# A change to a kernel

A Trainium2 kernel in raw Bass. Each change is traced through the code before it is run; then its result is given, and at the end why.

## The inputs

From the reference program:

~~~python
kernel_name = 'mk_decoder_postln_d2_seqx_r8_c8c1a5'
~~~

The reference program's inputs, by name, type and shape:

~~~text
x: float32 [8, 128, 128]
ctx_768: float32 [8, 120, 96]
L0_attn_W_qkv: float32 [768, 128]
L0_attn_W_proj: float32 [128, 256]
L0_attn_lambda_q1: float32 [8]
L0_attn_lambda_q2: float32 [8]
L0_attn_lambda_k1: float32 [8]
L0_attn_lambda_k2: float32 [8]
L0_xattn_Wq: float32 [128, 128]
L0_xattn_bq: float32 [128]
L0_xattn_Wk: float32 [96, 128]
L0_xattn_bk: float32 [128]
L0_xattn_Wv: float32 [96, 128]
L0_xattn_bv: float32 [128]
L0_ffn_router_w: float32 [128, 8]
L0_ffn_w1: float32 [8, 128, 512]
L0_ffn_w2: float32 [8, 512, 128]
L1_attn_Wqkv: float32 [16, 128, 24]
L1_attn_bqkv: float32 [16, 24]
L1_attn_Wout: float32 [128, 128]
L1_attn_bout: float32 [128]
L1_xattn_w_q: float32 [128, 1024]
L1_xattn_w_kv: float32 [96, 2048]
L1_xattn_w_out: float32 [1024, 128]
L1_xattn_b_out: float32 [128]
L1_ffn_router_w: float32 [128, 16]
L1_ffn_router_b: float32 [16]
L1_ffn_w1: float32 [16, 128, 256]
L1_ffn_b1: float32 [16, 256]
L1_ffn_w2: float32 [16, 256, 128]
L1_ffn_b2: float32 [16, 128]
~~~

## The kernel

This version passes the check below. Parts that the changes do not touch are left out, as marked.

~~~python
from contextlib import ExitStack
import numpy as np
import concourse.bass as bass
from concourse import mybir
F32 = mybir.dt.float32
BF16 = mybir.dt.bfloat16
F32R = mybir.dt.float32r
I32 = mybir.dt.int32
ALU = mybir.AluOpType
ACT = mybir.ActivationFunctionType
AX = mybir.AxisListType
P = 128
B = 8
T = B * P
HALF = T // 2
L = 120
CD = 96
NH = 16
HD = 8
XD = 64
PAIRS = NH // 2
E0 = 8
F0 = 512 // P
E1 = 16
TOPK = 4
F1 = 256 // P
PARTS = 3
QUAD = 32
PIECES = 2
HEAD_BITS = -4096
EPS = 1e-5
RING = 8
LOADS = 3
LEAD = (6, 4, 2, 5, 4)
AHEAD_KEYS = 6
FIRST_KEYS = 2
BIG = -1e30
BANK_M0, BANK_M1, BANK_S, BANK_T, BANK_O = 0, 1, 2, 4, 6
BANK_V, BANK_M = 6, 7
BANK_PART = (BANK_M0, BANK_M1, BANK_O, BANK_O + 1)
C_ID, C_TRI, C_COSQ, C_SINQ, C_COSK, C_SINK, C_CS, C_CT = (P * n for n in range(8))
C_IOTA = 8 * P
C_R8 = C_IOTA + T
C_R16 = C_R8 + B * E0
C_EOFF = C_R16 + B * E1
C_SLOT = C_EOFF + B * E0
C_ALL = C_SLOT + E0
C_PICK = C_ALL
C_HOST = C_PICK + 4 * P
def constant_table():
    t = np.zeros((P, C_HOST), np.float32)
    n = np.arange(P)
    t[:, C_ID:C_ID + P] = np.eye(P)
    t[:, C_TRI:C_TRI + P] = n[:, None] <= n[None, :]
    inv = (1.0 / np.float32(10000.0) ** (np.arange(0, 2 * HD, 2, dtype=np.float32) / np.float32(2 * HD)))
    angle = (n.astype(np.float32)[None, :] * inv.astype(np.float32)[:, None]).astype(np.float32)
    cos, sin = np.tile(np.cos(angle), (NH, 1)), np.tile(np.sin(angle), (NH, 1))
    scale = HD ** -0.5
    t[:, C_COSQ:C_COSQ + P], t[:, C_SINQ:C_SINQ + P] = cos * scale, sin * scale
    t[:, C_COSK:C_COSK + P], t[:, C_SINK:C_SINK + P] = cos, sin
    t[:, C_CS:C_CS + P] = np.where(n[None, :] > n[:, None], BIG, 0.0)
    t[:, C_CT:C_CT + P] = np.where(n[:, None] > n[None, :], BIG, 0.0)
    t[:, C_IOTA:C_IOTA + T] = np.arange(T)[None, :]
    t[:, C_R8:C_R8 + B * E0] = (np.arange(B * E0) % 8 != 0)[None, :]
    t[:, C_R16:C_R16 + B * E1] = (np.arange(B * E1) % E1 != 0)[None, :]
    t[:, C_EOFF:C_EOFF + B * E0] = (np.arange(B * E0) // B * P)[None, :]
    quadrant, of_head, of_batch = n // QUAD, n % 16 // 4, n % 4
    for k in range(4):
        t[:, C_PICK + k * P:C_PICK + (k + 1) * P] = ((of_head == quadrant) & (of_batch == k))[:, None]
    t[:, C_SLOT:C_SLOT + E0] = np.arange(E0)[None, :] * P + n[:, None]
    return t
class Turns:
    def __init__(self, count):
        order = [("s", v, h) for v in range(2) for h in range(2)]
        for n in range(count):
            order += [("t", n, 0), ("t", n, 1)]
            if n + 2 < count:
                order += [("s", n + 2, 0), ("s", n + 2, 1)]
        self.order, self.at = order, {use: p for p, use in enumerate(order)}
    def first_bank(self, kind, v, h):
        return 2 * (self.at[kind, v, h] % 3)
    def earlier(self, kind, v, h):
        p = self.at[kind, v, h]
        return self.order[p - 3] if p >= 3 else None
class Chain:
    def __init__(self, eng, sem):
        self.eng, self.sem, self.n = eng, sem, 0
    def __call__(self, ins):
        ins.then_inc(self.sem, 1)
        self.n = self.n + 1
    def wait(self):
        self.eng.wait_ge(self.sem, self.n)
    def enter(self, i, first, stride):
        self.entered, self.stride = self.n, stride
        self.n = (i - first) * stride + self.entered
    def leave(self, times):
        self.n = self.entered + times * self.stride
def decoder_kernel(nc, d, out):
    with ExitStack() as ctx:
        def sb(name, shape, dt=F32):
            return ctx.enter_context(nc.sbuf_tensor(name, shape, dt))
        def sem(name):
            return ctx.enter_context(nc.semaphore(name))
        ps = ctx.enter_context(nc.psum_tensor("ps", [P, 8, 512], F32))
        con = sb("con", [P, C_ALL])
        identb, trib, onesb, causS, causT = (sb(n, [P, P], BF16) for n in ("identb", "trib", "onesb", "causS", "causT"))
        one = sb("one", [P, 1])
        xres = sb("xres", [P, B, P])
        racc = sb("racc", [P, B, P])
        xT = sb("xT", [P, T])
        ctxT = sb("ctxT", [CD, B * L])
        wqk0 = sb("wqk0", [P, 4, P])
        wv0 = sb("wv0", [P, 2 * P])
        wproj0 = sb("wproj0", [P, 2, P])
        lamin = sb("lamin", [P, 4, HD])
        lams = sb("lams", [P, 8])
        wqB, wkB, wvB = sb("wqB", [P, P]), sb("wkB", [CD, P]), sb("wvB", [CD, P])
        bqB, bkB, bvB = sb("bqB", [P, 1]), sb("bkB", [P, 1]), sb("bvB", [P, P])
        rw0 = sb("rw0", [P, E0])
        with nc.sbuf_tensor("late", [P, 2, 4, HALF], F32R) as late:
            pass
        w1a = sb("w1a", [P, E0, F0 * P])
        w2a = sb("w2a", [P, E0, F0, P])
        before = w2a[:].rearrange("p e f n -> p (e f n)")
        kTB = before[:, 0:960].rearrange("p (a b) -> p a b", a=2)
        vB = before[:, 1024:1024 + B * 132].rearrange("p (b n) -> p b n", b=B)
        wqkD, wvD, woD = sb("wqkD", [P, 2, P]), sb("wvD", [P, P]), sb("woD", [P, P])
        bqkD, bvD, boD = sb("bqkD", [P, 2]), sb("bvD", [P, P]), sb("boD", [P, P])
        boE = sb("boE", [P, P])
        rw1, rb1, b2s = sb("rw1", [P, E1]), sb("rb1", [P, E1]), sb("b2s", [E1, P])
        with nc.sbuf_tensor("near", [P, 2, 4, HALF], F32R) as near:
            pass
        weightsE = sb("weightsE", [P, 2, 16, P])
        pick = sb("pick", [P, 4, P], F32R)
        probs = sb("probs", [P, 2, 16, P])
        outT = sb("outT", [P, 512])
# ... lines 137 to 151 left out
        def area(at, *shape, dt=F32, rows=P):
            n = int(np.prod(shape)) * (2 if dt == BF16 else 4) // 4
            a = arena[0:rows, at:at + n]
            if dt == BF16:
                a = a.bitcast(BF16)
            names = "abcd"[:len(shape)]
            return a.rearrange(f"p ({' '.join(names)}) -> p {' '.join(names)}",
                               **dict(zip(names[1:], shape[1:]))) if len(shape) > 1 else a
# ... lines 160 to 178 left out
        def keys_E(n, half):
            cols = slice(half * 480, (half + 1) * 480)
            if n < 4:
                return kA[:, n, cols]
            if n < AHEAD_KEYS:
                at = 2 * (n - 4) + half
                return kB[:, at] if at < 3 else wqk0[:].rearrange("p a b -> p (a b)")[:, 0:480]
            return kE[:, n - AHEAD_KEYS, cols]
# ... lines 187 to 189 left out
        def vE(n):
            if n < 4:
                return area(9216 + n * T, B, P, rows=L)
            return before[0:L, (n - 4) * T:(n - 3) * T].rearrange("p (b n) -> p b n", b=B)
# ... lines 194 to 199 left out
        ROW = 4 * HALF
        KEYS = PIECES * P * ROW
        stacks = nc.dram_tensor("stacks", [2 * KEYS], F32, kind="Internal")
        ident = con[:, C_ID:C_ID + P]
        fill = onesb[:].unsqueeze(1).to_broadcast([P, 4, P])
        def bank(n, k=1):
            return ps[:, n, :] if k == 1 else ps[:, n:n + k, :].rearrange("p a b -> p (a b)")
        def tiles(ap, n, w):
            return ap[:, 0:n * w].rearrange("p (a b) -> p a b", b=w)
        maxima_bank = bank(BANK_M)[:, 0:P]
        def pair_of(turns, kind, v, h):
            first = turns.first_bank(kind, v, h)
            return ps[:, first:first + 2, :].rearrange("p a (t n) -> p (a t) n", n=P)
        def place(v, count):
            return v // (count // 2), v % (count // 2) // 2, v % 2
        def over(ap, n):
            return ap.unsqueeze(1).to_broadcast([ap.shape[0], n, ap.shape[1]])
        def half_of(ap, half):
            return ap[:, 4 * half:4 * half + 4, :]
        def early(n, k):
            return isinstance(n, int) and n < k
        def late_head(n, count):
            return isinstance(n, int) and n >= count
        def along(ap, n):
            return ap.unsqueeze(2).to_broadcast([ap.shape[0], ap.shape[1], n])
# ... lines 225 to 230 left out
        class Heads:
            def __init__(self, n, turns):
# ... lines 233 to 243 left out
                self.mt = sem(n + "_mt")
                self.mc = sem(n + "_mc")
                self.st = sem(n + "_st")
                self.exp = sem(n + "_exp")
# ... lines 248 to 256 left out
        A, D = Heads("a", 0), Heads("d", NH // RING)
# ... lines 258 to 280 left out
            def load(dst, src, signal):
                sp.dma_start(dst, src).then_inc(signal, 16)
# ... lines 283 to 302 left out
            def load_stacks(a, v, count):
                c, m, half = place(v, count)
                at = 4 * HD * m * ROW + (2 * c + half) * HALF
                slot, signal = v % RING, a.stack[v % RING]
                sp.dma_start(keys_of[slot].bitcast(F32), bass.AP(stacks, KEYS + 4 * HD * m * ROW + at, [[ROW, 8 * HD], [0, 2], [1, HALF]])
                             ).then_inc(signal, 16)
                for p in range(PIECES):
                    sp.dma_start(queries_of[slot][p:P:2, :].bitcast(F32), bass.AP(stacks, p * P * ROW + at, [[ROW, 4 * HD], [0, 2], [1, HALF]])
                                 ).then_inc(signal, 16)
            def heads(a, first, count, total):
                for v in range(first, first + count):
                    if v >= RING:
                        sp.wait_ge(a.st, 2 * (v - RING + 1))
                    load_stacks(a, v, total)
            def keep_queries(c, p):
                sp.dma_start(bass.AP(stacks, p * P * ROW + c * T, [[ROW, P], [1, T]]), rope[:, 2 * c + 1 - p, :]).then_inc(A.kept, 16)
            def keep_keys(c, p):
                sp.dma_start(bass.AP(stacks, KEYS + p * ROW + c * T, [[2 * ROW, P], [1, T]]), rope[:, 4 + 2 * c + 1 - p, :]
                             ).then_inc(A.kept, 16)
# ... lines 322 to 358 left out
            def weights(pair, slot):
                sp.dma_start(wE[:, slot, :], d["wqE"][:, bass.ds(pair * P, P)]).then_inc(e_w[slot], 16)
# ... lines 361 to 370 left out
            def up_weights(e, slot):
                sp.dma_start(w1s[:, slot, :], d["w1b"][bass.ds(e, 1), :, :]).then_inc(g_w1[slot], 16)
                sp.dma_start(b1s[:, slot, :], d["b1"][bass.ds(e, 1), :, :]).then_inc(g_w1[slot], 16)
            def down_weights(e, slot):
                sp.dma_start(w2s[:, slot, :, :], d["w2b"][bass.ds(e, 1), :, :, :]).then_inc(g_w2[slot], 16)
# ... lines 376 to 392 left out
        def _(pool):
            for n, (tile, value) in enumerate((
                    (onesb[:], 1.0), (one[:], 1.0), (mhalf[:], -0.5), (vB[:, :, P:P + 1], 1.0), (vs[:], 0.0),
                    (vs[:, :, :, 16:17], 1.0))):
                nc.gpsimd.memset(tile, value).then_inc(fixed, 1)
                pool.wait_ge(fixed, n + 1)
            pch = Chain(pool, pchain)
            def sum_rotary(n, turn):
                pool.wait_ge(A.mul, turn)
                nc.gpsimd.tensor_tensor(rope[:, 2 * n, :], rope[:, 2 * n, :], rope[:, 2 * n + 1, :],
                                        ALU.subtract if n % 2 == 0 else ALU.add).then_inc(A.full, 1)
            def low_piece(a, n, turn):
                pool.wait_ge(a.hi, turn)
                nc.gpsimd.tensor_tensor(rope[:, 2 * n, :], rope[:, 2 * n, :], rope[:, 2 * n + 1, :], ALU.subtract
                                        ).then_inc(a.qlo, 1)
            def values(a, v, count):
                c, m, half = place(v, count)
                wide = 16 if a is A else 8
                at = 64 * m + (0 if a is A else 8 * c)
                tiles_of = vall[:, 4 * half:4 * half + 4, 64 * m:64 * m + 64].rearrange("p b (j d) -> p j b d", j=4)
                if a is D:
                    tiles_of = tiles_of[:, :, :, 8 * c:8 * c + 8]
                nc.gpsimd.tensor_copy(vs[:, v % 2, :, 0:wide].rearrange("p (j b) d -> p j b d", j=4), tiles_of).then_inc(a.vs, 1)
            def split_maxima(a, v):
                pool.wait_ge(a.mhi, v + 1)
                nc.gpsimd.tensor_tensor(mparts[:, v % 2, :, 16:32], over(negm[:, v % 2, :], 4), mparts[:, v % 2, :, 0:16],
                                        ALU.subtract).then_inc(a.msplit, 1)
            def add_outputs(v):
                c, m, half = place(v, NH)
                pool.wait_ge(A.div, v + 1)
                second = ot[:, half]
                pch(nc.gpsimd.tensor_tensor(second, second, along(lams[:, 5:6].to_broadcast([P, 16]), 16), ALU.mult))
                pch.wait()
                both = oall[:, 4 * half:4 * half + 4, 64 * m:64 * m + 64].rearrange("p b (j d) -> p j b d", j=4)
                nc.gpsimd.tensor_tensor(both, both, second.rearrange("p (j b) d -> p j b d", j=4), ALU.add).then_inc(A.norm, 1)
            def heads(a, count):
                pool.wait_ge(a.vall, 4 if a is A else 2)
                split_maxima(a, 0)
                split_maxima(a, 1)
                for n in range(count + 2):
# ... lines 433 to 436 left out
                    if n + 2 < count:
                        split_maxima(a, n + 2)
                    if a is A and n - 2 >= NH // 2:
                        add_outputs(n - 2)
            sum_rotary(0, 1)
            sum_rotary(1, 2)
            low_piece(A, 0, 2)
            sum_rotary(3, 4)
            low_piece(A, 1, 3)
            low_piece(A, 3, 4)
            def rsqrt(k, half):
                s = slice(4 * half, 4 * half + 4)
                pool.wait_ge(ln_var, 2 * k + half + 1)
                pch(nc.gpsimd.tensor_scalar(rstd[:, s], mv[:, s, 1], EPS, None, ALU.add))
                pch.wait()
                nc.gpsimd.tensor_tensor(rstd[:, s], rstd[:, s], mhalf[:, s], ALU.pow).then_inc(ln_rstd, 1)
            def add_bias(k, bias):
                pool.wait_ge(ln_xT, 2 * k)
                pool.wait_ge(ln_out, 2 * k)
                nc.gpsimd.tensor_tensor(xres[:], xres[:], over(bias[:], B), ALU.add).then_inc(resb, 1)
            heads(A, NH)
            rsqrt(0, 0)
            rsqrt(0, 1)
            pool.wait_ge(ld_x, 16 * 7)
            add_bias(1, bvB)
            rsqrt(1, 0)
            rsqrt(1, 1)
            pool.wait_ge(A.norm, NH // 2)
            nc.gpsimd.memset(vs[:, :, :, 8:9], 1.0).then_inc(fixed, 1)
            pool.wait_ge(fixed, 7)
            rsqrt(2, 0)
            rsqrt(2, 1)
            pool.wait_ge(ld_d, 16 * 11)
            add_bias(3, boD)
            low_piece(D, 0, 1)
            heads(D, PAIRS)
            rsqrt(3, 0)
            rsqrt(3, 1)
            add_bias(4, boE)
            def pair_norm(n, slot):
                for g in range(4):
                    pool.wait_ge(e_rz, n * 4 + g + 1)
                    weights = probs[:, slot, 4 * g:4 * g + 4, 0:L]
                    nc.gpsimd.tensor_tensor(weights, weights, along(rzE[:, slot, 4 * g:4 * g + 4], L), ALU.mult
                                            ).then_inc(e_norm, 1)
            with pool.Fori(0, PAIRS // 2) as i:
                for u in range(2):
                    pair_norm(i * 2 + u, u)
            rsqrt(4, 0)
            rsqrt(4, 1)
            rsqrt(5, 0)
            rsqrt(5, 1)
        @block.tensor
        def _(pe):
            mm = nc.tensor.matmul
            def keep_busy(count, at):
                for _ in range(count):
                    mm(bank(at), onesb[:], fill, start=True, stop=True)
            def free_banks(a, kind, n):
                for h in range(2):
                    old = a.use.earlier(kind, n, h)
                    if old is not None:
                        pe.wait_ge(a.max if old[0] == "s" else a.exp, 2 * old[1] + old[2] + 1)
            def head_banks(a, kind, n, causal, mask):
                free_banks(a, kind, n)
                banks = [bank(a.use.first_bank(kind, n, j // 2) + j % 2) for j in range(4)]
                if causal:
                    for o in banks:
                        mm(tiles(o, 4, P), identb[:], over(mask[:], 4), start=True, stop=False)
                return banks
            def scores(a, n, causal):
                q, k = queries_of[n % RING], keys_of[n % RING]
                banks = head_banks(a, "s", n, causal, causS)
                for b in range(4):
                    cols = slice(b * P, (b + 1) * P)
                    for j in range(4):
                        rows = slice(QUAD * j, QUAD * j + QUAD)
                        last = mm(banks[j][:, cols], q[rows, cols], k[rows, cols], start=not causal, stop=not causal or b == 3)
                        if b == 3 and j % 2 == 1:
                            last.then_inc(a.s, 1)
            def scores_t(a, n, causal):
                q, k = queries_of[n % RING], keys_of[n % RING]
                banks = head_banks(a, "t", n, causal, causT)
                pe.wait_ge(a.mc, n + 1)
                for b in range(4):
                    cols = slice(b * P, (b + 1) * P)
                    for j in range(4):
                        rows = slice(QUAD * j, QUAD * j + QUAD)
                        mm(banks[j][:, cols], k[rows, cols], q[rows, cols], start=not causal, stop=False)
                    for j in range(4):
                        rows = slice(QUAD * j, QUAD * j + QUAD)
                        last = mm(banks[j][:, cols], pick[rows, b, :], mT[rows, n % 2, :], start=False, stop=not causal or b == 3)
                        if b == 3 and j % 2 == 1:
                            last.then_inc(a.st, 1)
            def head_maxima(a, n):
                pe.wait_ge(a.msplit, n + 1)
                if n >= 1:
                    pe.wait_ge(a.mc, n)
                if n >= 3:
                    pe.wait_ge(a.div, n - 2)
                nc.tensor.transpose(maxima_bank, mparts[:, n % 2].rearrange("p a b -> p (a b)"), ident).then_inc(a.mt, 1)
            def head_values(a, n, part):
                if part == 0:
                    pe.wait_ge(a.vs, n + 1)
                    if n >= 1:
                        pe.wait_ge(a.ot, n)
                pe.wait_ge(a.exp, 2 * n + part + 1)
                for t in range(8 * part, 8 * part + 8):
                    j, k = divmod(t, 4)
                    last = mm(bank(BANK_V)[32 * k:32 * k + 32, j * P:(j + 1) * P], vs[:, n % 2, t, :], probs[:, n % 2, t, :],
                              start=True, stop=True)
                if part == 1:
                    last.then_inc(a.pv, 1)
            def head_token(a, n, count):
                pe.wait_ge(a.ot, n + 1)
                pe.wait_ge(a.mc, min(n + 3, count))
                if a is A and n + 2 > FIRST_KEYS:
                    pe.wait_ge(ka_copied, min(n + 2 - FIRST_KEYS, 2 * AHEAD_KEYS))
                if n >= 1:
                    pe.wait_ge(a.div, n)
                for k in range(4):
                    last = nc.tensor.transpose(bank(BANK_M)[:, k * P:(k + 1) * P], outT[:, k * P:(k + 1) * P], ident)
                last.then_inc(a.to, 1)
            def keys_ahead(n, pair, half):
                if pair == 0 and half == 0:
                    pe.wait_ge(ld_d, 16 * 11)
                pe.wait_ge(A.mc, n + 2)
                pe.wait_ge(A.div, n - 1)
                mm(bank(BANK_M)[:, 0:480], wkA[:, pair * P:(pair + 1) * P], ctxT[:, half * 480:(half + 1) * 480],
                   start=True, stop=True).then_inc(ka_made, 1)
            def heads(a, count, causal):
                def loaded(n):
                    pe.wait_ge(a.stack[n % RING], (a.turns + n // RING + 1) * 16 * LOADS)
                for n in range(2):
                    loaded(n)
                    scores(a, n, causal)
                    keep_busy(LEAD[n], BANK_V)
                head_maxima(a, 0)
                keep_busy(LEAD[2], BANK_V)
                for n in range(count + 2):
                    if n < count:
                        scores_t(a, n, causal)
                    if n == 0:
                        keep_busy(LEAD[3], BANK_V)
                    if n >= 2:
                        head_token(a, n - 2, count)
                    if 0 <= n - 1 < count:
                        head_values(a, n - 1, 0)
                    if n + 2 < count:
                        loaded(n + 2)
                        scores(a, n + 2, causal)
                    if n + 1 < count:
                        head_maxima(a, n + 1)
                    if n == 0:
                        keep_busy(LEAD[4], BANK_V)
                    if 0 <= n - 1 < count:
                        head_values(a, n - 1, 1)
                    if a is A and 0 <= n - FIRST_KEYS < 2 * AHEAD_KEYS:
                        keys_ahead(n, *divmod(n - FIRST_KEYS, 2))
            def finish(a, chunks, w):
                keep_busy(5, BANK_T)
                pe.wait_ge(a.norm, PAIRS)
                per = 4 // chunks
                banks = (BANK_S, BANK_S + 1, BANK_T, BANK_T + 1)
                for g in range(B // per):
                    for k in range(per):
                        for c in range(chunks):
                            o = bank(banks[g])[:, (k * chunks + c) * P:(k * chunks + c + 1) * P]
                            last = nc.tensor.transpose(o, oall[:, g * per + k, c * P:(c + 1) * P], ident)
                    last.then_inc(a.post, 1)
                for half in range(2):
                    pe.wait_ge(a.postc, (half + 1) * B // per // 2)
                    for k in range(4):
                        b = 4 * half + k
                        for c in range(chunks):
                            last = mm(bank(BANK_O + half)[:, k * P:(k + 1) * P], oT[:, b, c, :],
                                      w[:, c, :] if chunks == 2 else w[:],
                                      start=c == 0, stop=c == chunks - 1)
                    last.then_inc(a.y, 1)
            def to_feature_half(k, half, first=BANK_M0):
                pe.wait_ge(ln_out, 2 * k + half + 1)
                for j in range(4):
                    last = nc.tensor.transpose(bank(first + half)[:, j * P:(j + 1) * P], xres[:, 4 * half + j, :], ident)
                last.then_inc(ln_tp, 1)
            def to_feature(k):
                for half in range(2):
                    to_feature_half(k, half)
            pe.wait_ge(fixed, 1)
            keep_busy(9, BANK_M0)
            pe.wait_ge(ld_a, 32)
            for t in range(4):
                for half in range(2):
                    if t == 0 and half == 1:
                        pe.wait_ge(ld_h, 16)
                    last = mm(bank(2 * t + half), wqk0[:, t, :], xT[:, half * HALF:(half + 1) * HALF],
                              start=True, stop=True)
                last.then_inc(A.qk, 1)
            pe.wait_ge(ld_b, 16)
            pe.wait_ge(A.mul, 2)
            for g in range(4):
                for k in range(2):
                    b = 2 * g + k
                    last = mm(bank(g)[:, k * 256:(k + 1) * 256], xT[:, b * P:(b + 1) * P], wv0[:], start=True, stop=True)
                last.then_inc(A.vps, 1)
            pe.wait_ge(ld_x, 16 * 7)
            pe.wait_ge(A.mul, 4)
            for half in range(2):
                mm(bank(4 + half)[:, 0:480], wkB[:], ctxT[:, half * 480:(half + 1) * 480],
                   start=True, stop=True).then_inc(bkv, 1)
            for half in range(2):
                for k in range(4):
                    b = 4 * half + k
                    last = mm(bank(6 + half)[0:L, k * P:(k + 1) * P], ctxT[:, b * L:(b + 1) * L], wvB[:],
                              start=True, stop=True)
                last.then_inc(bkv, 1)
            pe.wait_ge(A.vall, 4)
            keep_busy(4, BANK_M0)
            pe.wait_ge(bkvc, 4)
            pe.wait_ge(fixed, 6)
            pe.wait_ge(tables, 5)
            heads(A, NH, causal=False)
            finish(A, 2, wproj0)
            keep_busy(10, BANK_T)
            to_feature(0)
            for half in range(2):
                pe.wait_ge(ln_xT, half + 1)
                mm(bank(BANK_S + half), wqB[:], xT[:, half * HALF:(half + 1) * HALF], start=True, stop=True).then_inc(b_q, 1)
            kb = before[:, 0:960]
            for half in range(2):
                pe.wait_ge(b_qc, half + 1)
                for k in range(4):
                    b = 4 * half + k
                    last = mm(bank(BANK_T + half)[:, k * L:(k + 1) * L], qB[:, b, :], kb[:, b * L:(b + 1) * L],
                              start=True, stop=True)
                last.then_inc(b_s, 1)
            for half in range(2):
                pe.wait_ge(b_exp, half + 1)
                for k in range(4):
                    last = nc.tensor.transpose(bank(BANK_S + half)[0:L, k * P:(k + 1) * P], probs[:, 0, 4 * half + k, 0:L],
                                               ident)
                last.then_inc(b_pt, 1)
            for g, (lo, hi) in enumerate(((0, 3), (3, 6), (6, 8))):
                o = bank((BANK_T, BANK_T + 1, BANK_O + 1)[g])
                pe.wait_ge(b_ptc, 1 if hi <= 4 else 2)
                for b in range(lo, hi):
                    last = mm(o[:, (b - lo) * 129:(b - lo + 1) * 129], probs[0:L, 1, b, :], vB[0:L, b, 0:129],
                              start=True, stop=True)
                last.then_inc(b_pv, 1)
            keep_busy(10, BANK_M1)
            to_feature(1)
            pe.wait_ge(ld_r, 16 * 2)
            for b in range(B):
                pe.wait_ge(ln_xT, 2 + b // 4 + 1)
                last = mm(bank(BANK_S)[:, b * E0:(b + 1) * E0], xT[:, b * P:(b + 1) * P], rw0[:], start=True, stop=True)
            last.then_inc(f_log, 1)
            keep_busy(4, BANK_M0)
            pe.wait_ge(f_one, 2)
            mm(bank(BANK_S + 1)[:, 0:B * E0], trib[:], smb[:, 0, :], start=True, stop=False)
            mm(bank(BANK_S + 1)[:, 0:B * E0], onesb[:], smb[:, 1, :], start=False, stop=True).then_inc(f_cnt, 1)
            pe.wait_ge(f_slot, 1)
            keep_busy(5, BANK_M0)
            pe.wait_ge(f_part, 2)
            pe.wait_ge(f_mid, 2)
            pe.wait_ge(f_hi, 2)
            for b in range(B):
                pe.wait_ge(f_sel, b + 1)
                for half in range(2):
                    for p in range(PARTS):
                        last = mm(bank(BANK_O + half), xpart[:, p, b, :], sel[:, b, half * HALF:(half + 1) * HALF],
                                  start=b == 0 and p == 0, stop=b == B - 1 and p == PARTS - 1)
                if b == B - 1:
                    last.then_inc(f_xin, 1)
            for b in range(B):
                last = mm(bank(BANK_T + b // 4)[:, b % 4 * P:(b % 4 + 1) * P],
                          sm[:, 9, b:b + 1].to_broadcast([P, P]), ident, start=True, stop=True)
                if b % 4 == 3:
                    last.then_inc(f_srow, 1)
            pe.wait_ge(ld_f, 16 * 2)
            for e in range(E0 + 1):
                if e < E0:
# ... lines 717 to 719 left out
                    for f in range(F0):
                        last = mm(bank(BANK_S + e % 2)[:, f * P:(f + 1) * P], w1a[:, e, f * P:(f + 1) * P],
                                  xin[:, e * P:(e + 1) * P], start=True, stop=True)
                    last.then_inc(f_up, 1)
                if e > 0:
# ... lines 725 to 731 left out
            for b in range(B):
                o = bank(BANK_T + b // 4)[:, b % 4 * P:(b % 4 + 1) * P]
                for e in range(E0):
                    if b == 0 and e % 2 == 0:
                        pe.wait_ge(f_epart, e // 2 + 1)
                    for p in range(PARTS):
                        last = mm(o, selT[:, e, b * P:(b + 1) * P], epart[:, p, e, :],
                                  start=e == 0 and p == 0, stop=e == E0 - 1 and p == PARTS - 1)
                if b % 4 == 3:
                    last.then_inc(f_y, 1)
            keep_busy(10, BANK_S)
            to_feature(2)
            def project_values(n, first):
                for half in range(2):
                    if 1 <= n < AHEAD_KEYS:
                        pe.wait_ge(e_vc, 2 * (n - 1) + half + 1)
                    for k in range(4):
                        b = 4 * half + k
                        last = mm(bank(first + half)[0:L, k * P:(k + 1) * P], ctxT[:, b * L:(b + 1) * L],
                                  wvA[:, n * P:(n + 1) * P], start=True, stop=True)
                    last.then_inc(e_v, 1)
            def project_late_keys(k):
                if k > 0:
                    pe.wait_ge(e_kc, 2 * k)
                for half in range(2):
                    mm(bank(BANK_T + half)[:, 0:480], wkL[:, k * P:(k + 1) * P], ctxT[:, half * 480:(half + 1) * 480],
                       start=True, stop=True).then_inc(e_k, 1)
            pe.wait_ge(f_r, 2)
            for t in range(2):
                for half in range(2):
                    pe.wait_ge(ln_xT, 4 + half + 1)
                    last = mm(bank(2 + 2 * t + half), wqkD[:, t, :], xT[:, half * HALF:(half + 1) * HALF],
                              start=True, stop=True)
                last.then_inc(D.qk, 1)
            for half in range(2):
                for k in range(4):
                    b = 4 * half + k
                    last = mm(bank(6 + half)[:, k * P:(k + 1) * P], xT[:, b * P:(b + 1) * P], wvD[:], start=True, stop=True)
                last.then_inc(D.vps, 1)
            pe.wait_ge(e_wv, 32)
# ... lines 772 to 775 left out
            pe.wait_ge(e_vc, 2 * AHEAD_KEYS)
            heads(D, PAIRS, causal=True)
            finish(D, 1, woD)
            def project_queries(n, slot):
                for half in range(2):
                    if n >= 2:
                        pe.wait_ge(e_oc, 2 * (n - 2) + half + 1)
                    mm(bank(BANK_O + half), wE[:, slot, :], xT[:, half * HALF:(half + 1) * HALF],
                       start=True, stop=True).then_inc(e_q, 1)
            def pair_scores(n, slot, half):
                first = (BANK_S, BANK_M0)[half]
# ... lines 787 to 789 left out
                for k in range(4):
                    b = 4 * half + k
                    for j in range(2):
                        rows = slice(XD * j, XD * j + XD)
                        last = mm(bank(first + j)[:, k * L:(k + 1) * L], qE[rows, slot, b, :],
                                  keys_E(n, half)[rows, k * L:(k + 1) * L], start=True, stop=True)
                        if k == 3:
                            last.then_inc(e_s, 1)
            def pair_weights(n, slot, g):
                pe.wait_ge(e_norm, n * 4 + g + 1)
                if n == 0:
                    pe.wait_ge(e_kc, 4)
                if not early(4 * n + g, 2):
                    pe.wait_ge(e_ptc, n * 4 + g - 1)
                for k in range(4):
                    last = nc.tensor.transpose(bank(BANK_T + g % 2)[0:L, k * P:(k + 1) * P],
                                               probs[:, slot, 4 * g + k, 0:L], ident)
                last.then_inc(e_pt, 1)
            def pair_values(n, slot):
                for half in range(2):
                    pe.wait_ge(e_ptc, n * 4 + 2 * half + 2)
                    if n >= 1:
                        pe.wait_ge(e_oc, n * 2 + half - 1)
                    for b in range(4 * half, 4 * half + 4):
                        for j in range(2):
                            last = mm(bank(BANK_O + half)[64 * j:64 * j + 64, b % 4 * P:(b % 4 + 1) * P],
                                      vE(n)[:, b, 64 * j:64 * j + 64], ptE[:, slot, 8 * half + 4 * j + b % 4, :], start=True, stop=True)
                    last.then_inc(e_pv, 1)
            def pair_step(n, slot, turn, last=False):
                if not last:
                    pe.wait_ge(e_w[1 - slot], (turn + slot) * 16)
                    project_queries(n + 1, 1 - slot)
                    if n == 0:
                        project_late_keys(1)
                    pair_scores(n + 1, 1 - slot, 0)
                    pair_scores(n + 1, 1 - slot, 1)
                for g in range(4):
                    pair_weights(n, slot, g)
                pair_values(n, slot)
            pe.wait_ge(D.y, 2)
            for n in range(AHEAD_KEYS, PAIRS):
                project_values(n, (BANK_S, BANK_T)[n - AHEAD_KEYS])
            keep_busy(3, BANK_M0)
            to_feature_half(3, 0)
            keep_busy(2, BANK_M0 + 1)
            to_feature_half(3, 1)
            pe.wait_ge(ln_xT, 8)
# ... lines 837 to 842 left out
            def project_out(at, half, blocks, pairs):
                for k in blocks:
                    b = 4 * half + k
                    for p in pairs:
                        last = mm(bank(at)[:, k * P:(k + 1) * P], otall[:, p, b * P:(b + 1) * P], woE[:, p, :],
                                  start=p == pairs[0], stop=p == pairs[-1])
                return last
            OLDER, NEWER = range(0, PAIRS - 2), range(PAIRS - 2, PAIRS)
# ... lines 851 to 870 left out
            def up_half(e, slot, turn, half):
                pe.wait_ge(g_w1[slot], turn * 32)
                for f in range(F1):
                    u = F1 * half + f
                    if early(e, 2) and e == 1:
                        pe.wait_ge(g_gelu, F1 * 2 * half + f + 1)
                    elif not early(e, 1):
                        pe.wait_ge(g_gelu, e * 4 + u - 3)
                    mm(bank(BANK_S + u), w1s[:, slot, f * P:(f + 1) * P], xT[:, half * HALF:(half + 1) * HALF],
                       start=True, stop=True).then_inc(g_up, 1)
            def up(e, slot, turn):
                for half in range(2):
                    up_half(e, slot, turn, half)
# ... lines 884 to 898 left out
            up_half(1, 1, 1, 0)
            keep_busy(4, BANK_T)
            to_feature_half(4, 1, BANK_O)
            pe.wait_ge(ln_xT, 8 + 2)
            up_half(0, 0, 1, 1)
            for b in range(B):
                last = mm(bank(BANK_O)[:, b * E1:(b + 1) * E1], xT[:, b * P:(b + 1) * P], rw1[:], start=True, stop=True)
            last.then_inc(g_log, 1)
            down(0, 0, 1, first=True)
            up_half(1, 1, 1, 1)
            pe.wait_ge(g_c, 1)
# ... lines 910 to 917 left out
            for half in range(2):
                for k in range(4):
                    b = 4 * half + k
                    last = mm(bank(BANK_O + half)[:, k * P:(k + 1) * P], oT[0:E1, b, 0, :], b2s[:], start=True, stop=True)
                last.then_inc(g_b2, 1)
            pe.wait_ge(g_acc, 2)
            down(1, 1, 1, first=True)
            with pe.Fori(1, E1 // 2 - 1) as i:
                for u in range(2):
# ... lines 927 to 932 left out
        def _(act):
            ach = Chain(act, achain)
            def fn(o, i, f, **kw):
                return nc.scalar.activation(o, i, f, **kw)
            def heads(a, count):
                def exponentials(n, h):
                    act.wait_ge(a.st, 2 * n + h + 1)
                    if h == 0 and n >= 2:
                        act.wait_ge(a.pv, n - 1)
                    fn(probs[:, n % 2, 8 * h:8 * h + 8, :], pair_of(a.use, "t", n, h), ACT.Exp).then_inc(a.exp, 1)
                def copy_maxima(n):
                    act.wait_ge(a.mt, n + 1)
                    fn(mT[:, n % 2, :], maxima_bank, ACT.Copy).then_inc(a.mc, 1)
                def copy_outputs(n):
                    act.wait_ge(a.pv, n + 1)
                    if n >= 1:
                        act.wait_ge(a.to, n)
                    fn(outT[:], bank(BANK_V), ACT.Copy).then_inc(a.ot, 1)
                copy_maxima(0)
                for n in range(count + 1):
# ... lines 953 to 957 left out
                    if n >= 1:
                        copy_outputs(n - 1)
                    if a is A and 0 <= n - FIRST_KEYS < 2 * AHEAD_KEYS:
                        i = n - FIRST_KEYS
                        if i == 0:
                            act.wait_ge(A.kept, 16 * 8)
                        act.wait_ge(ka_made, i + 1)
                        fn(keys_E(i // 2, i % 2), bank(BANK_M)[:, 0:480], ACT.Copy
                           ).then_inc(ka_copied, 1)
            def finish(a, chunks):
                per = 4 // chunks
                banks = (BANK_S, BANK_S + 1, BANK_T, BANK_T + 1)
                for g in range(B // per):
                    act.wait_ge(a.post, g + 1)
                    o = oT[:, g * per:(g + 1) * per, 0:chunks, :]
                    fn(o, bank(banks[g]).rearrange("p (a b c) -> p a b c", b=chunks, c=P), ACT.Copy).then_inc(a.postc, 1)
            def feature_copy(k, half, first=BANK_M0):
                act.wait_ge(ln_tp, 2 * k + half + 1)
                fn(xT[:, half * HALF:(half + 1) * HALF], bank(first + half), ACT.Copy).then_inc(ln_xT, 1)
            def feature_copies(k):
                for half in range(2):
                    feature_copy(k, half)
            def table_of(f):
                ach(fn(lams[:, 7:8], one[:], f))
                ach.wait()
# ... lines 983 to 985 left out
            def values(g):
                act.wait_ge(A.vps, g + 1)
                fn(vall[:, 2 * g:2 * g + 2, :], bank(g).rearrange("p (a b) -> p a b", a=2), ACT.Copy).then_inc(A.vall, 1)
# ... lines 989 to 998 left out
            for half in range(2):
                act.wait_ge(bkv, 2 + half + 1)
                fn(vB[0:L, 4 * half:4 * half + 4, 0:P], tiles(bank(6 + half)[0:L, :], 4, P), ACT.Copy).then_inc(bkvc, 1)
            heads(A, NH)
            finish(A, 2)
# ... lines 1004 to 1008 left out
            for half in range(2):
                act.wait_ge(b_pt, half + 1)
                fn(probs[0:L, 1, 4 * half:4 * half + 4, :], tiles(bank(BANK_S + half)[0:L, :], 4, P), ACT.Copy).then_inc(b_ptc, 1)
            for half in range(2):
                act.wait_ge(ln_out, 2 + half + 1)
# ... lines 1014 to 1027 left out
            def hi_part(q):
                act.wait_ge(f_dn, 2 * q + 2)
                fn(epart[:, 0, 2 * q:2 * q + 2, :], tiles(bank(BANK_PART[q]), 2, P), ACT.Copy).then_inc(f_ehi, 1)
            def mid_part(q):
                act.wait_ge(f_erest, q + 1)
                fn(epart[:, 1, 2 * q:2 * q + 2, :], eout[:, 2 * q:2 * q + 2, :], ACT.Copy).then_inc(f_emid, 1)
# ... lines 1034 to 1047 left out
            def copy_values(n, first):
                for half in range(2):
                    act.wait_ge(e_v, n * 2 + half + 1)
                    fn(vE(n)[:, 4 * half:4 * half + 4, :], tiles(bank(first + half)[0:L, :], 4, P),
                       ACT.Copy).then_inc(e_vc, 1)
            for n in range(AHEAD_KEYS):
# ... lines 1054 to 1056 left out
            def copy_queries(n, slot):
                for half in range(2):
                    act.wait_ge(e_q, n * 2 + half + 1)
                    if n >= 2:
                        act.wait_ge(e_s, 4 * (n - 2) + 2 * half + 2)
                    fn(qE[:, slot, 4 * half:4 * half + 4, :], tiles(bank(BANK_O + half), 4, P),
                       ACT.Copy, scale=XD ** -0.5).then_inc(e_qa, 1)
            def copy_late_keys(k):
                for half in range(2):
                    act.wait_ge(e_k, 2 * k + half + 1)
                    fn(keys_E(AHEAD_KEYS + k, half), bank(BANK_T + half)[:, 0:480], ACT.Copy).then_inc(e_kc, 1)
            def pair_exps(n, slot, g):
                act.wait_ge(e_sub, n * 4 + g + 1)
                tile = probs[:, slot, 4 * g:4 * g + 4, 0:L]
                fn(tile, tile, ACT.Exp).then_inc(e_exp, 1)
            def pair_weights(n, slot, g):
                act.wait_ge(e_pt, n * 4 + g + 1)
                if g == 0 and not early(n, 2):
                    act.wait_ge(e_pv, 2 * (n - 1))
                fn(ptE[:, slot, 4 * g:4 * g + 4, :], tiles(bank(BANK_T + g % 2)[0:L, :], 4, P), ACT.Copy).then_inc(e_ptc, 1)
            def pair_outputs(n, half):
                act.wait_ge(e_pv, n * 2 + half + 1)
                fn(otall[:, n, half * HALF:(half + 1) * HALF], bank(BANK_O + half), ACT.Copy).then_inc(e_oc, 1)
# ... lines 1080 to 1108 left out
            def gelus(e, slot, halves=(0, 1), made=None):
                for half in halves:
                    for f in range(F1):
                        u = F1 * half + f
                        act.wait_ge(g_up, e * 4 + u + 1 if made is None else made + f + 1)
                        if u == 0 and made is None:
                            act.wait_ge(g_dn, e * 2 - 2)
                        fn(hid1[:, slot, f, half * HALF:(half + 1) * HALF], bank(BANK_S + u), ACT.Gelu,
                           bias=b1s[:, slot, f:f + 1]).then_inc(g_gelu, 1)
# ... lines 1118 to 1126 left out
            for half in range(2):
                act.wait_ge(g_ct, half + 1)
                fn(oT[0:E1, 4 * half:4 * half + 4, 0, :], tiles(bank(BANK_O + half)[0:E1, :], 4, P), ACT.Copy).then_inc(g_ctc, 1)
            with act.Fori(1, E1 // 2) as i:
                for u in range(2):
# ... lines 1132 to 1134 left out
        def _(dve):
            dch = Chain(dve, dchain)
            tt, ts, stt = nc.vector.tensor_tensor, nc.vector.tensor_scalar, nc.vector.scalar_tensor_tensor
            def link(ins):
                dch(ins)
                dch.wait()
            def heads(a, count, finish_head):
                def maxima(n, h):
                    dve.wait_ge(a.s, 2 * n + h + 1)
                    if h == 0 and n >= 2:
                        dve.wait_ge(a.msplit, n - 1)
                    nc.vector.tensor_reduce(negm[:, n % 2, 8 * h:8 * h + 8], pair_of(a.use, "s", n, h), AX.X, ALU.max,
                                            negate=True).then_inc(a.max, 1)
                def high_maxima(n):
                    dve.wait_ge(a.max, 2 * n + 2)
                    if n >= 2:
                        dve.wait_ge(a.mt, n - 1)
                    ts(mparts[:, n % 2, :, 0:16].bitcast(I32), over(negm[:, n % 2, :], 4).bitcast(I32), HEAD_BITS, None,
                       ALU.bitwise_and).then_inc(a.mhi, 1)
                for n in range(-2, count + 2):
# ... lines 1155 to 1160 left out
            def finish_a(v, slot):
                c, m, half = place(v, NH)
                dve.wait_ge(A.to, v + 1)
                o = tiles(bank(BANK_M), 16, 32)
                link(nc.vector.reciprocal(rz[:], o[:, :, 16]))
                if c == 0:
# ... lines 1167 to 1173 left out
            def finish_d(v, slot):
                c, m, half = place(v, PAIRS)
                dve.wait_ge(D.to, v + 1)
                o = tiles(bank(BANK_M), 16, 32)
                link(nc.vector.reciprocal(rz[:], o[:, :, 8]))
                to = oall[:, 4 * half:4 * half + 4, 64 * m:64 * m + 64].rearrange("p b (j d) -> p j b d", j=4)
                tt(to[:, :, :, 8 * c:8 * c + 8], o[:, :, 0:8].rearrange("p (j b) d -> p j b d", j=4),
                   along(rz[:], 8).rearrange("p (j b) d -> p j b d", j=4), ALU.mult).then_inc(D.div, 1)
            def high_piece(a, n):
                return ts(rope[:, 2 * n + 1, :].bitcast(I32), rope[:, 2 * n, :].bitcast(I32), HEAD_BITS, None, ALU.bitwise_and
                          ).then_inc(a.hi, 1)
            def low_keys(a, n, turn):
                dve.wait_ge(a.hi, turn)
                tt(rope[:, 2 * n, :], rope[:, 2 * n, :], rope[:, 2 * n + 1, :], ALU.subtract).then_inc(a.klo, 1)
            def ln_stats(k, half):
                s = range(4 * half, 4 * half + 4)
                for b in s:
                    dch(nc.vector.bn_stats(bst[:, b, :], racc[:, b, :]))
                dch.wait()
                for b in s:
                    last = nc.vector.bn_aggr(mv[:, b, :], bst[:, b, :])
                    if b < s[-1]:
                        dch(last)
                last.then_inc(ln_var, 1)
            def ln_apply(k, half):
                s = range(4 * half, 4 * half + 4)
                dve.wait_ge(ln_rstd, 2 * k + half + 1)
                for b in s:
                    last = ts(xres[:, b, :], racc[:, b, :], mv[:, b, 0:1], rstd[:, b:b + 1], ALU.subtract, ALU.mult)
                    if b < s[-1]:
                        dch(last)
                last.then_inc(ln_out, 1)
            dve.wait_ge(ld_c, 16)
            def rotary(n, t0, cos, sin):
                mine, other = (t0, t0 + 2) if n % 2 == 0 else (t0 + 2, t0)
                for k, (at, table) in enumerate(((mine, cos), (other, sin))):
                    last = tt(rope[:, 2 * n + k, :].rearrange("p (a b) -> p a b", b=P),
                              bank(at, 2).rearrange("p (a b) -> p a b", b=P), over(con[:, table:table + P], B), ALU.mult)
                    if k == 0:
                        dch(last)
                last.then_inc(A.mul, 1)
            def rotate(n):
                dve.wait_ge(A.qk, 2 if n < 2 else 4)
                rotary(n, 0 if n < 2 else 4, *((C_COSQ, C_SINQ) if n < 2 else (C_COSK, C_SINK)))
# ... lines 1218 to 1239 left out
            for half in range(2):
                dve.wait_ge(A.y, half + 1)
                link(tt(half_of(racc, half), tiles(bank(BANK_O + half), 4, P), half_of(xres, half), ALU.add))
                ln_stats(0, half)
            ln_apply(0, 0)
            ln_apply(0, 1)
            for half in range(2):
                dve.wait_ge(b_q, half + 1)
                ts(qB[:, 4 * half:4 * half + 4, :], tiles(bank(BANK_S + half), 4, P), bqB[:, 0:1], float(P) ** -0.5,
                   ALU.add, ALU.mult).then_inc(b_qc, 1)
            for half in range(2):
                dve.wait_ge(b_s, half + 1)
                s = tiles(bank(BANK_T + half), 4, L)
                nc.vector.tensor_reduce(negm[:, 0, 4 * half:4 * half + 4], s, AX.X, ALU.max).then_inc(b_max, 1)
                dve.wait_ge(b_max, half + 1)
# ... lines 1255 to 1257 left out
            for g, (lo, hi) in enumerate(((0, 3), (3, 6), (6, 8))):
                o = tiles(bank((BANK_T, BANK_T + 1, BANK_O + 1)[g]), hi - lo, 129)
                dve.wait_ge(b_pv, g + 1)
                link(nc.vector.reciprocal(rz[:, lo:hi], o[:, :, P]))
# ... lines 1262 to 1278 left out
            def by_token(n):
                return sm[:, n, 0:B * E0].rearrange("p (b e) -> p b e", e=E0)
            def by_expert(ap):
                return ap.rearrange("p (e b) -> p b e", b=B)
            logits = tiles(bank(BANK_S), B, E0)
            dve.wait_ge(f_log, 1)
            link(nc.vector.tensor_reduce(sm[:, 5, 0:B], logits, AX.X, ALU.max))
# ... lines 1286 to 1311 left out
            for q in range(E0 // 2):
                two = slice(2 * q, 2 * q + 2)
                dve.wait_ge(f_ehi, q + 1)
                tt(eout[:, two, :], tiles(bank(BANK_PART[q]), 2, P), epart[:, 0, two, :], ALU.subtract).then_inc(f_erest, 1)
                dve.wait_ge(f_emid, q + 1)
                tt(epart[:, 2, two, :], eout[:, two, :], epart[:, 1, two, :], ALU.subtract).then_inc(f_epart, 1)
# ... lines 1318 to 1338 left out
            for half in range(2):
                dve.wait_ge(D.vps, half + 1)
                tt(vall[:, 4 * half:4 * half + 4, 0:P], tiles(bank(6 + half), 4, P), over(bvD[:], 4), ALU.add).then_inc(D.vall, 1)
            heads(D, PAIRS, finish_d)
            dve.wait_ge(resb, 2)
            for half in range(2):
                dve.wait_ge(D.y, half + 1)
                link(tt(half_of(racc, half), tiles(bank(BANK_O + half), 4, P), half_of(xres, half), ALU.add))
                ln_stats(3, half)
            ln_apply(3, 0)
            ln_apply(3, 1)
            def pair_maxima(n, slot):
                if not early(n, 2):
                    dve.wait_ge(e_pt, 4 * (n - 1))
                for g in range(4):
                    dve.wait_ge(e_s, n * 4 + g + 1)
                    s = tiles(bank((BANK_S, BANK_S + 1, BANK_M0, BANK_M0 + 1)[g]), 4, L)
                    nc.vector.tensor_reduce(negm[:, slot, 4 * g:4 * g + 4], s, AX.X, ALU.max).then_inc(e_max, 1)
                    dve.wait_ge(e_max, n * 4 + g + 1)
                    tt(probs[:, slot, 4 * g:4 * g + 4, 0:L], s, along(negm[:, slot, 4 * g:4 * g + 4], L),
                       ALU.subtract).then_inc(e_sub, 1)
            def pair_sums(n, slot):
                if not early(n, 2):
                    dve.wait_ge(e_norm, 4 * (n - 1))
                for g in range(4):
                    r = rzE[:, slot, 4 * g:4 * g + 4]
                    dve.wait_ge(e_exp, n * 4 + g + 1)
                    link(nc.vector.tensor_reduce(r, probs[:, slot, 4 * g:4 * g + 4, 0:L], AX.X, ALU.add))
                    nc.vector.reciprocal(r, r).then_inc(e_rz, 1)
# ... lines 1368 to 1378 left out
            for half in range(2):
                if half == 0:
                    dve.wait_ge(e_y, 1)
                    link(tt(half_of(racc, 0), tiles(bank(BANK_M0), 4, P), half_of(xres, 0), ALU.add))
                    dve.wait_ge(e_y, 2)
                    link(tt(half_of(racc, 0), tiles(bank(BANK_S), 4, P), half_of(racc, 0), ALU.add))
                else:
                    dve.wait_ge(e_y, 3)
                    link(tt(half_of(racc, 1), tiles(bank(BANK_M1), 4, P), half_of(xres, 1), ALU.add))
                ln_stats(4, half)
                ln_apply(4, half)
            def b16(n):
                return sm[:, n, :].rearrange("p (b e) -> p b e", e=E1)
            dve.wait_ge(g_log, 1)
            link(tt(b16(5), tiles(bank(BANK_O), B, E1), over(rb1[:], B), ALU.add))
            top = sm[:, 9, 0:B * 8].rearrange("p (b k) -> p b k", k=8)
            for b in range(B):
# ... lines 1396 to 1412 left out
            for half in range(2):
                dve.wait_ge(g_b2, half + 1)
                tt(half_of(racc, half), tiles(bank(BANK_O + half), 4, P), half_of(xres, half), ALU.add).then_inc(g_acc, 1)
            def accumulate(e, slot, half):
                banks = (BANK_M0, BANK_O)[slot]
                dve.wait_ge(g_dn, e * 2 + half + 1)
                dve.wait_ge(g_acc, e * 2 + half + 1)
                for k in range(4):
                    b = 4 * half + k
                    last = stt(racc[:, b, :], bank(banks + half)[:, k * P:(k + 1) * P],
                               sm[:, 11, bass.ds(b * E1 + e, 1)], racc[:, b, :], ALU.mult, ALU.add)
                    if k < 3:
                        dch(last)
                last.then_inc(g_acc, 1)
# ... lines 1427 to 1444 left out
def kernel(**inputs):
# ... lines 1446 to 1451 left out
    def pair_order(w):
        n = w.shape[1]
        return w.reshape(PAIRS, 2, n, HD).transpose(2, 0, 3, 1).reshape(n, P)
# ... lines 1455 to 1483 left out
    for name, v in arrays.items():
        v = np.ascontiguousarray(v)
        feed[f"in_{name}"] = v
        d[name] = nc.dram_tensor(f"in_{name}", v.shape, mybir.dt.from_np(v.dtype), kind="ExternalInput").ap()
    out = nc.dram_tensor("out", (P, B, P), F32, kind="ExternalOutput").ap()
# ... lines 1489 to 1492 left out
~~~

## The check

Each version is built for the chip and then run in the instruction-level simulator with its race detector on. The run must end, and the outputs must be finite and agree with the reference within bounds. A version can fail by a data race, a semaphore race, a deadlock, NaN or inf, wrong values, a read of memory that it has not written, or a refusal by the build. The simulator fills memory that was never written with NaN and refuses most reads of bytes that still belong to an earlier tile. The race detector takes semaphore waits and drains, with what follows from them, as order. Queue order serves between TensorE's matmuls and transposes, except in the row-tile case below; on another engine it does not order a compute instruction's write after an earlier compute instruction's read, whatever the distance. It also counts as data races, when nothing orders them, two engines on one PSUM bank and 32-partition quadrant, reads included; two matmuls from different row tiles of one tiling mode into one bank and quadrant; and two Pool instructions in which different Q7 cores both read or both write the same 16 partitions, the cores being counted from each operand's start partition. A wait on an engine's compute instruction covers its earlier compute instructions. Most reads of SBUF or PSUM bytes last written under another tensor's name are refused, padding included.

## Change 1, to the kernel above

~~~diff
--- before.py
+++ after.py
@@ -33,7 +33,8 @@
 LOADS = 3
 LEAD = (6, 4, 2, 5, 4)
 AHEAD_KEYS = 6
-FIRST_KEYS = 2
+FIRST_KEYS = 3
+DENSE = (4, 3) + (2,) * 12 + (2, 2)
 BIG = -1e30
 BANK_M0, BANK_M1, BANK_S, BANK_T, BANK_O = 0, 1, 2, 4, 6
 BANK_V, BANK_M = 6, 7
@@ -540,6 +541,8 @@
                     pe.wait_ge(a.vs, n + 1)
                     if n >= 1:
                         pe.wait_ge(a.ot, n)
+                    if a is A:
+                        keep_busy(DENSE[n], BANK_V)
                 pe.wait_ge(a.exp, 2 * n + part + 1)
                 for t in range(8 * part, 8 * part + 8):
                     j, k = divmod(t, 4)
@@ -591,6 +594,9 @@
                         keep_busy(LEAD[4], BANK_V)
                     if 0 <= n - 1 < count:
                         head_values(a, n - 1, 1)
+                    if a is A and n == 1:
+                        for _ in range(3):
+                            mm(tiles(bank(BANK_M), 4, P)[:, 1:4, :], onesb[:], over(onesb[:], 3), start=True, stop=True)
                     if a is A and 0 <= n - FIRST_KEYS < 2 * AHEAD_KEYS:
                         keys_ahead(n, *divmod(n - FIRST_KEYS, 2))
             def finish(a, chunks, w):
~~~

### Trace

1. The hunks.
- Hunk 1: `FIRST_KEYS` goes from 2 to 3, and `DENSE` is added with 2+12+2 = 16 entries. It touches `keys_ahead`, the `ka_made` and `ka_copied` counts, `head_token` and the ACT key copy.
- Hunk 2: `keep_busy(DENSE[n], BANK_V)` in `head_values` part 0, for A only. It writes bank 6 after the `a.vs` and `a.ot` waits.
- Hunk 3: at PE loop n == 1, three matmuls write bank 7 (`BANK_M`), columns 128:512, all 128 partitions, after `head_values(a, 0, 1)`.

2. Hunk 2, index and operands. `head_values(a, n - 1, 0)` takes heads 0..15, and `DENSE` has indices 0..15. `onesb` is bf16 SBUF, written by the first Pool memset and covered by `pe.wait_ge(fixed, 1)`. The output is 512 fp32, one bank.

3. Hunk 2, can a filler collide with a reader of bank 6? The reader is `fn(outT[:], bank(BANK_V), ACT.Copy).then_inc(a.ot, 1)`.
- Head 0: no `copy_outputs` can have run, since it waits `a.pv >= 1`, raised later on PE.
- Head 7: `pe.wait_ge(a.ot, 7)` covers copies 0..6.
- Head 15: `ot >= 15` covers copies 0..14.
- Copy n waits `pv >= n+1`, which comes from the value matmuls issued after the fillers. The Trainium skill, "TensorE: Matmul & The Clock Gate", states that matmuls start and end in program order.
- The value matmuls use `start=True` over j 0..3 and k 0..3, so all 512 columns and 128 partitions are overwritten. No filler data survives.

4. Hunk 3, operands. The output `[:, 1:4, :]` is [128, 3, 128] and `over(onesb[:], 3)` is [128, 3, 128], 384 columns inside one bank. Both are legal.

5. Hunk 3, what else is on bank 7 at that moment? PE order at n = 1:
- `scores_t(1)`, which waits `mc >= 2`?
- `head_values(0, 0)`, `scores(3)`, `head_maxima(2)`, `head_values(0, 1)`, then the new matmuls.

6. Correction of the count in step 5: `pe.wait_ge(a.mc, n + 1)` with n = 1 is `mc >= 2`, which covers `copy_maxima(0)` and `copy_maxima(1)`. `head_maxima(a, 2)` also waits `a.mc >= 2`. It then transposes into `maxima_bank = bank(BANK_M)[:, 0:P]` and raises `mt` to 3.

7. `copy_maxima(2)` is `act.wait_ge(a.mt, 3)`, then `fn(mT[:, 0, :], maxima_bank, ACT.Copy).then_inc(a.mc, 1)`. It reads bank 7, columns 0:128, on all four quadrants, and raises `mc` to 3. The call site is among the lines left out. The call must exist, because `scores_t(2)` waits `mc >= 3` in the passing code.

8. Does PE wait for `mc >= 3` before the new matmuls? Between `head_maxima(2)` and them stands only `head_values(0, 1)`, whose wait is `pe.wait_ge(a.exp, 2)`. That is `exponentials(0, 1)`. It covers `copy_maxima(2)` only if ACT issues that copy earlier. PE's `head_values(0, 0)` waits `exp >= 1` before `head_maxima(2)`, so `exponentials(0, 0)` precedes `copy_maxima(2)` on ACT, or the passing code would hang. The place of `exponentials(0, 1)` is in ACT lines 953 to 957, left out. The printed lines give no wait on `mc >= 3`. The key matmul that stood at n = 2 has `pe.wait_ge(A.mc, n + 2)` before touching this bank; the new writes have none.

9. Does ACT wait for the new matmuls instead? They increment nothing, and `copy_maxima(2)` waits only on `mt >= 3`, raised before them. The columns are disjoint (0:128 against 128:512). The Trainium skill, "PSUM — Partial Sum Buffer", states that two engines on one bank and quadrant collide even at different columns, and the check counts this as a data race. On the printed lines the PE write and the ACT read are unordered.

10. Hunk 1, PE side. `keys_ahead` now runs at n = 3..14.
- n = 3: waits `mc >= 5` (`copy_maxima(4)`, after `head_maxima(4)` in the same trip) and `div >= 2` (finish of head 1, after `head_token(1)` in the same trip).
- n = 14: `mc >= 16` and `div >= 13`, both reachable with 16 heads.
Both of these readers of bank 7 are covered.

11. Hunk 1, next writer of bank 7. `head_token(h)` at trip h+2 waits `ka_copied >= min(h - 1, 12)` when h > 1.
- h = 2, trip 4: waits 1, the copy of trip 3's keys.
- h = 13, trip 15: waits 12, the last copy.
Each key copy is done before the transposes overwrite it.

12. Hunk 1, ACT side. The copy i = n − 3 comes in ACT trip n, after `copy_outputs(n - 1)`, which needs `pv >= n` and `to >= n - 1`. PE trip n raises both before `keys_ahead(n)`. ACT n runs to 16, so i reaches 11. No cycle shows on the printed lines.

13. Weighing. Hunks 1 and 2 close on their waits. Hunk 3 writes bank 7 with no printed order against ACT's `copy_maxima(2)` read of the same bank and quadrants. The only possible cover is `exp >= 2`, which depends on an unseen ACT order. The forecast is a PSUM bank conflict at trip 1 of A's heads.

Verdict before the run: it fails with a data race (chance of passing: 30 in 100).

### Result

The version failed with a data race.

~~~text
PsumBankConflict: PSUM bank conflict (core 0): Activation READ(ps) and the earlier PE WRITE(ps) both use PSUM bank 7, partitions 0-31, and nothing orders them: the earlier instruction is PE instruction #214 and engine Activation is only synchronized with PE instructions through #203.
Prior Instruction I-807 :  PE Matmult out=[dt.float32@ps_set+3712:[[4096, 128], [1, 384]]] in=[dt.bfloat16@onesb_set:[[128, 128], [0, 3], [1, 128]], dt.bfloat16@onesb_set:[[128, 128], [1, 128]]] start_tensor_calc=True stop_tensor_calc=True tile_size=(128, 128) tile_position=(0, 0) 
Current Instruction I-4420 : ACT Activation wait:S[a_mt]>=3 out=[dt.float32r@mT_set:[[256, 128], [1, 128]]] in=[dt.float32@ps_set+3584:[[4096, 128], [1, 128]], 0, 1, 0] func=ActivationFunctionType.Copy  update:S[a_mc]++1
~~~

## Trying a fix

Steps 8 and 9 found it: the 384-column write is the new matmul at column 128 of bank 7, and the read is `copy_maxima(2)`, waiting `a_mt` >= 3. PE must wait for `a.mc` >= 3 before those matmuls, matching `keys_ahead`'s `n + 2`.

~~~diff
--- before.py
+++ after.py
@@ -596,4 +596,5 @@
                         head_values(a, n - 1, 1)
                     if a is A and n == 1:
+                        pe.wait_ge(a.mc, n + 2)
                         for _ in range(3):
                             mm(tiles(bank(BANK_M), 4, P)[:, 1:4, :], onesb[:], over(onesb[:], 3), start=True, stop=True)
~~~

With `mc` >= 3 the reads of maxima 0 to 2 precede the fillers, and `copy_maxima(3)` waits for the later `mt` >= 4. The risk is a deadlock through the left-out ACT order, but `mt` 3, `st` 4 and `pv` 1 are all raised by PE before the new wait. The shifted key turns keep their counts: `ka_copied` reaches 12. A second hidden fault remains possible, though none shows in the printed lines. Chance of passing: 91 in 100.

The patched version passed the check.

The run confirms the cause and shows no deadlock from the new wait; the patched version was not run on a chip. The patch cures the fault and keeps all three hunks. It gives up the overlap of the three fillers with `copy_maxima(2)`; `scores_t` waits `mc >= 3` in the next trip anyway. Hunks 1 and 2 passed only together with hunk 3.

## Why change 1 failed

The rule is that of the check and of the Trainium skill, "PSUM — Partial Sum Buffer": two engines on one bank and quadrant collide, disjoint columns included.

The kernel before the change had no TensorE write to bank 7 between `head_maxima(a, 2)` and `head_token(a, 0, count)`. The latter waits `a.mc >= min(0 + 3, 16)` = 3, so `copy_maxima(2)` had finished before the next write.

By that page a chip would be harmed when the accesses overlap: `PSUM_COLLISION`, and mostly wrong data for the reader, here the maxima in `mT` (not run).

The trace in hindsight. The forecast was right. Steps 8 and 9 decided it, and both hold. Steps 7, 8 and 12 rested partly on the left-out ACT loop, step 10 on the left-out `A.div` increment in `finish_a`. The result settles the doubt of steps 8 and 13: `exp >= 2` does not cover `copy_maxima(2)`. The patched version keeps `FIRST_KEYS = 3` and the `DENSE` fillers unchanged, which agrees in the simulator with steps 3 and 10 to 12. The trace named no second fault, and the run of the patched version showed none.

To carry over. For a filler matmul added into a PSUM bank that another engine reads, find the increment that releases each read. Check that PE waits for that read's completion count before the filler, or that the read waits for an increment on the filler itself or on a later TensorE matmul or transpose. Disjoint columns give no protection inside one bank and quadrant.
